# Expert routing moved into the tail of the FFN up-projection, with its scratch relocated and the last-group order on PE, ACT and DVE rearranged

A Trainium2 kernel in raw Bass, reviewed for correctness before it was run.

## The reference

~~~python
import numpy as np
import jax
import jax.numpy as jnp
def _softmax(x, axis=-1):
    return jax.nn.softmax(x, axis=axis)
def _gelu(x):
    return jax.nn.gelu(x, approximate=True)
def _silu(x):
    return jax.nn.silu(x)
def _sigmoid(x):
    return jax.nn.sigmoid(x)
def _layernorm(x, axis=-1, eps=1e-05):
    m = jnp.mean(x, axis=axis, keepdims=True)
    v = jnp.var(x, axis=axis, keepdims=True)
    return (x - m) / jnp.sqrt(v + eps)
def _scatter_add(tgt, idx, src, axis=0):
    return tgt.at[idx].add(src)
def _segment_sum(src, seg, n):
    return jax.ops.segment_sum(src, seg, n)
kernel_name = 'mk_macaron_d1_jaxref_r4_8f0a59'
def setup_inputs(seed: int=0):
    np.random.seed(seed)
    _w = jnp.asarray
    def _L0_attn_setup():
        import jax, jax.numpy as jnp
        import numpy as np
        B, S, H, R, L = (4, 512, 512, 512, 512)
        W_SCALE = 0.02
        def _reference_tuple_inner(x, w_f, w_i, w_v, w_q, w_ro, w_aux, w_up, w_gate, w_down, init_state):
            b, s, _ = x.shape
            f = jnp.tanh(jnp.einsum('bsh,hr->bsr', x, w_f))
            g = jax.nn.sigmoid(jnp.einsum('bsh,hr->bsr', x, w_i)) * jax.nn.silu(jnp.einsum('bsh,hr->bsr', x, w_v))
            def step(state, fg):
                ft, gt = fg
                state = ft * state + gt
                return (state, state)
            s0 = jnp.broadcast_to(init_state, (b, init_state.shape[0]))
            _, states = jax.lax.scan(step, s0, (jnp.swapaxes(f, 0, 1), jnp.swapaxes(g, 0, 1)))
            states = jnp.swapaxes(states, 0, 1)
            q = jnp.einsum('bsh,hr->bsr', x, w_q)
            readout = jax.nn.silu(q * states)
            local = jnp.einsum('bsl,lh->bsh', jnp.einsum('bsh,hl->bsl', x, w_up) * jax.nn.silu(jnp.einsum('bsh,hl->bsl', x, w_gate)), w_down)
            out = jnp.einsum('bsr,rh->bsh', readout, w_ro) + local
            aux_pred = jnp.einsum('bsr,rh->bsh', jax.nn.silu(states[:, :-1]), w_aux)
            aux_target = jax.lax.stop_gradient(x[:, 1:])
            aux_loss = jnp.mean((aux_pred - aux_target) ** 2)
            return (out, aux_loss)
        key = jax.random.key(seed)
        ks = jax.random.split(key, 11)
        w = lambda k, shp: jax.random.normal(k, shp, jnp.float32) * W_SCALE
        return {'x': jax.random.normal(ks[0], (B, S, H), jnp.float32), 'w_f': w(ks[1], (H, R)), 'w_i': w(ks[2], (H, R)), 'w_v': w(ks[3], (H, R)), 'w_q': w(ks[4], (H, R)), 'w_ro': w(ks[5], (R, H)), 'w_aux': w(ks[6], (R, H)), 'w_up': w(ks[7], (H, L)), 'w_gate': w(ks[8], (H, L)), 'w_down': w(ks[9], (L, H)), 'init_state': jnp.zeros((R,), jnp.float32)}
    _L0_attn_in = _L0_attn_setup()
    def _L0_ffn_setup():
        import jax, jax.numpy as jnp
        import numpy as np
        BS, SLEN, DIM = (2, 512, 512)
        HIDDEN = 352
        E = 8
        TOP_K = 2
        ROUTE_SCALE = 1.0
        def _grouped_swiglu(xr, w1, w2, w3, group_sizes):
            xb = xr.astype(jnp.bfloat16)
            w1t = jnp.swapaxes(w1, 1, 2).astype(jnp.bfloat16)
            w3t = jnp.swapaxes(w3, 1, 2).astype(jnp.bfloat16)
            w2t = jnp.swapaxes(w2, 1, 2).astype(jnp.bfloat16)
            h = jax.nn.silu(jax.lax.ragged_dot(xb, w1t, group_sizes))
            h = h * jax.lax.ragged_dot(xb, w3t, group_sizes)
            return jax.lax.ragged_dot(h, w2t, group_sizes).astype(xr.dtype)
        key = jax.random.key(seed)
        ks = jax.random.split(key, 9)
        s = 0.02
        return {'x': jax.random.normal(ks[0], (BS, SLEN, DIM), jnp.float32), 'gate_w': jax.random.normal(ks[1], (E, DIM), jnp.float32) * s, 'w1': jax.random.normal(ks[2], (E, HIDDEN, DIM), jnp.float32) * s, 'w2': jax.random.normal(ks[3], (E, DIM, HIDDEN), jnp.float32) * s, 'w3': jax.random.normal(ks[4], (E, HIDDEN, DIM), jnp.float32) * s, 'sw1': jax.random.normal(ks[5], (HIDDEN, DIM), jnp.float32) * s, 'sw2': jax.random.normal(ks[6], (DIM, HIDDEN), jnp.float32) * s, 'sw3': jax.random.normal(ks[7], (HIDDEN, DIM), jnp.float32) * s, 'expert_bias': jnp.zeros((E,), jnp.float32)}
    _L0_ffn_in = _L0_ffn_setup()
    _d = {'L0_attn_x': _L0_attn_in['x'], 'L0_attn_w_f': _L0_attn_in['w_f'], 'L0_attn_w_i': _L0_attn_in['w_i'], 'L0_attn_w_v': _L0_attn_in['w_v'], 'L0_attn_w_q': _L0_attn_in['w_q'], 'L0_attn_w_ro': _L0_attn_in['w_ro'], 'L0_attn_w_aux': _L0_attn_in['w_aux'], 'L0_attn_w_up': _L0_attn_in['w_up'], 'L0_attn_w_gate': _L0_attn_in['w_gate'], 'L0_attn_w_down': _L0_attn_in['w_down'], 'L0_attn_init_state': _L0_attn_in['init_state'], 'L0_ffn_gate_w': _L0_ffn_in['gate_w'], 'L0_ffn_w1': _L0_ffn_in['w1'], 'L0_ffn_w2': _L0_ffn_in['w2'], 'L0_ffn_w3': _L0_ffn_in['w3'], 'L0_ffn_sw1': _L0_ffn_in['sw1'], 'L0_ffn_sw2': _L0_ffn_in['sw2'], 'L0_ffn_sw3': _L0_ffn_in['sw3'], 'L0_ffn_expert_bias': _L0_ffn_in['expert_bias']}
    _x0 = _d['L0_attn_x']
    _d['L0_attn_x'] = jax.random.normal(jax.random.fold_in(jax.random.key(seed), 1), (2, 2048, 512), dtype=_x0.dtype)
    del _x0
    return _d
def reference(L0_attn_x, L0_attn_w_f, L0_attn_w_i, L0_attn_w_v, L0_attn_w_q, L0_attn_w_ro, L0_attn_w_aux, L0_attn_w_up, L0_attn_w_gate, L0_attn_w_down, L0_attn_init_state, L0_ffn_gate_w, L0_ffn_w1, L0_ffn_w2, L0_ffn_w3, L0_ffn_sw1, L0_ffn_sw2, L0_ffn_sw3, L0_ffn_expert_bias):
    def _L0_attn_ref(x, w_f, w_i, w_v, w_q, w_ro, w_aux, w_up, w_gate, w_down, init_state):
        import jax, jax.numpy as jnp
        import numpy as np
        B, S, H, R, L = (4, 512, 512, 512, 512)
        W_SCALE = 0.02
        def _reference_tuple_inner(x, w_f, w_i, w_v, w_q, w_ro, w_aux, w_up, w_gate, w_down, init_state):
            b, s, _ = x.shape
            f = jnp.tanh(jnp.einsum('bsh,hr->bsr', x, w_f))
            g = jax.nn.sigmoid(jnp.einsum('bsh,hr->bsr', x, w_i)) * jax.nn.silu(jnp.einsum('bsh,hr->bsr', x, w_v))
            def step(state, fg):
                ft, gt = fg
                state = ft * state + gt
                return (state, state)
            s0 = jnp.broadcast_to(init_state, (b, init_state.shape[0]))
            _, states = jax.lax.scan(step, s0, (jnp.swapaxes(f, 0, 1), jnp.swapaxes(g, 0, 1)))
            states = jnp.swapaxes(states, 0, 1)
            q = jnp.einsum('bsh,hr->bsr', x, w_q)
            readout = jax.nn.silu(q * states)
            local = jnp.einsum('bsl,lh->bsh', jnp.einsum('bsh,hl->bsl', x, w_up) * jax.nn.silu(jnp.einsum('bsh,hl->bsl', x, w_gate)), w_down)
            out = jnp.einsum('bsr,rh->bsh', readout, w_ro) + local
            aux_pred = jnp.einsum('bsr,rh->bsh', jax.nn.silu(states[:, :-1]), w_aux)
            aux_target = jax.lax.stop_gradient(x[:, 1:])
            aux_loss = jnp.mean((aux_pred - aux_target) ** 2)
            return (out, aux_loss)
        return _reference_tuple_inner(x, w_f, w_i, w_v, w_q, w_ro, w_aux, w_up, w_gate, w_down, init_state)[0]
    def _L0_ffn_ref(x, gate_w, w1, w2, w3, sw1, sw2, sw3, expert_bias):
        import jax, jax.numpy as jnp
        import numpy as np
        BS, SLEN, DIM = (2, 512, 512)
        HIDDEN = 352
        E = 8
        TOP_K = 2
        ROUTE_SCALE = 1.0
        def _grouped_swiglu(xr, w1, w2, w3, group_sizes):
            xb = xr.astype(jnp.bfloat16)
            w1t = jnp.swapaxes(w1, 1, 2).astype(jnp.bfloat16)
            w3t = jnp.swapaxes(w3, 1, 2).astype(jnp.bfloat16)
            w2t = jnp.swapaxes(w2, 1, 2).astype(jnp.bfloat16)
            h = jax.nn.silu(jax.lax.ragged_dot(xb, w1t, group_sizes))
            h = h * jax.lax.ragged_dot(xb, w3t, group_sizes)
            return jax.lax.ragged_dot(h, w2t, group_sizes).astype(xr.dtype)
        bs, slen, dim = x.shape
        xt = x.reshape(bs * slen, dim)
        scores = jax.nn.sigmoid((xt @ gate_w.T).astype(jnp.float32))
        _, sel = jax.lax.top_k(scores + expert_bias[None, :], TOP_K)
        top_scores = jnp.take_along_axis(scores, sel, axis=1) * ROUTE_SCALE
        sel_flat = sel.reshape(-1)
        num_tokens_per_expert = jnp.zeros((E,), jnp.int32).at[sel_flat].add(1)
        order = jnp.argsort(sel_flat, stable=True)
        scores_sorted = top_scores.reshape(-1)[order].astype(x.dtype)
        tok_idx = order // TOP_K
        routed_in = xt[tok_idx] * scores_sorted[:, None]
        routed_out = _grouped_swiglu(routed_in, w1, w2, w3, num_tokens_per_expert)
        shared = jax.nn.silu(xt @ sw1.T) * (xt @ sw3.T) @ sw2.T
        out = shared.at[tok_idx].add(routed_out)
        return out.reshape(bs, slen, dim)
    x = L0_attn_x
    x = x + 0.5 * _L0_ffn_ref(_layernorm(x, axis=-1), L0_ffn_gate_w, L0_ffn_w1, L0_ffn_w2, L0_ffn_w3, L0_ffn_sw1, L0_ffn_sw2, L0_ffn_sw3, L0_ffn_expert_bias)
    x = x + _L0_attn_ref(_layernorm(x, axis=-1), L0_attn_w_f, L0_attn_w_i, L0_attn_w_v, L0_attn_w_q, L0_attn_w_ro, L0_attn_w_aux, L0_attn_w_up, L0_attn_w_gate, L0_attn_w_down, L0_attn_init_state)
    x = x + 0.5 * _L0_ffn_ref(_layernorm(x, axis=-1), L0_ffn_gate_w, L0_ffn_w1, L0_ffn_w2, L0_ffn_w3, L0_ffn_sw1, L0_ffn_sw2, L0_ffn_sw3, L0_ffn_expert_bias)
    return x
_drawn_inputs = setup_inputs
def setup_inputs(seed=0):
    import zlib
    import numpy as np
    out = dict(_drawn_inputs(seed))
    spreads = {'L0_attn_init_state': (0.0, 2.0), 'L0_ffn_expert_bias': (0.0, 0.484)}
    factors = {'L0_attn_w_f': 8.0,
     'L0_attn_w_i': 8.0,
     'L0_attn_w_v': 4.225,
     'L0_attn_w_q': 4.139,
     'L0_attn_w_ro': 4.126,
     'L0_ffn_gate_w': 3.514,
     'L0_ffn_w1': 2.771,
     'L0_ffn_w2': 2.753,
     'L0_ffn_w3': 2.754,
     'L0_attn_w_up': 4.424,
     'L0_attn_w_gate': 4.352,
     'L0_attn_w_down': 4.406}
    for name, (base, spread) in spreads.items():
        noise = np.random.default_rng([zlib.crc32(name.encode()), seed]).standard_normal(out[name].shape)
        drawn = base * np.exp(spread * noise) if base else spread * noise
        out[name] = jnp.asarray(drawn.astype(out[name].dtype))
    for name, factor in factors.items():
        out[name] = (out[name] * factor).astype(out[name].dtype)
    return out
~~~

## The kernel before

This version passed the check below.

Parts that the change does not touch are left out, as marked.

~~~python
from contextlib import ExitStack
import numpy as np
import concourse.bass as bass
from concourse import mybir
ALU = mybir.AluOpType
ACT = mybir.ActivationFunctionType
F32 = mybir.dt.float32
F32R = mybir.dt.float32r
BF16 = mybir.dt.bfloat16
I32 = mybir.dt.int32
U32 = mybir.dt.uint32
AX = mybir.AxisListType.X
PE = mybir.EngineType.PE
P = 128
T = 4096
D = 512
KD = D // P
GT = 512
NG = T // GT
J = GT // P
NT = T // P
SEQ_G = NG // 2
E = 8
F = 352
FW = [128, 128, 96]
FP = 3 * P
EX1, EX3, EX2, EXN = 0, KD * F, 2 * KD * F, 2 * KD * F + 3 * D
ST = 2 * T // P + E
M = 8
EPS = 1e-5
FAR = -1e30
C_ID, C_TRI, C_ONE, C_REV, C_RST, C_THR, C_TIX, C_KEEP, C_MH = np.cumsum(
    [0, P, P, P, E, E * NT, 64, ST, NG]).tolist()
C_N = C_MH + J
def constants():
    c = np.zeros((P, C_N), np.float32)
    c[:, C_ID:C_ID + P] = np.eye(P)
    c[:, C_TRI:C_TRI + P] = np.triu(np.ones((P, P)), 1)
    c[:, C_ONE:C_ONE + P] = 1
    c[:, C_REV:C_REV + E] = E - np.arange(E)
    c[:, C_RST:C_RST + E * NT] = (np.arange(E * NT) % NT != 0)
# ... lines 42 to 46 left out
def need(eng, sem, count):
    if isinstance(count, int) and count <= 0:
        return
    eng.wait_ge(sem, count)
def need_after(eng, done, done_count, *waits):
    waits = [(s, c if isinstance(c, int) else eng.to_reg(c)) for s, c in waits]
    eng.wait_ge(done, done_count)
    for s, c in waits:
        need(eng, s, c)
def build(nc, x_d, w1g_d, w3_d, w2_d, ex_d, mats_d, init_d, bias_d, const_d, out_d):
    ctx = ExitStack()
    with ctx:
        sorted_d = nc.dram_tensor("sorted_rows", [ST * P, D], BF16).ap()
        expert_d = nc.dram_tensor("expert_rows", [ST * P, D], BF16).ap()
        resid_d = [nc.dram_tensor(f"resid{n}", [T, D], F32).ap() for n in range(2)]
        mid_d = nc.dram_tensor("after_recurrent", [T, D], F32).ap()
# ... lines 63 to 67 left out
        LOW, HIGH = 16512, 229368
        top = [LOW]
        def sb(name, shape, dt, at=None):
            size = 4 if dt in (F32, F32R, I32, U32) else 2
            for s in shape[1:]:
                size *= s
            off = top[0] if at is None else at
            t = nc.alloc_sbuf_tensor_at(name, shape, dt, offset=off)
            if at is None:
                top[0] += (size + 31) // 32 * 32
            return t
        cst = sb("cst", [P, C_N], F32)
        ident = cst[:, C_ID:C_ID + P]
        bias = sb("bias", [P, E], F32)
        init_in = sb("init_in", [P, KD], F32)
# ... lines 83 to 101 left out
        w3lo = sb("w3lo", [P, KD, F], F32R)
        sh2 = top[0]
        w2hi = sb("w2hi", [P, 3, D], F32R)
        w2lo = sb("w2lo", [P, 3, D], F32R)
        xg = [sb(f"xg{u}", [P, J, D], F32) for u in range(2)]
        xt = top[0]
        xthi = [sb(f"xthi{u}", [P, KD, GT], F32R) for u in range(2)]
        xtlo = [sb(f"xtlo{u}", [P, KD, GT], F32R) for u in range(2)]
        hid = top[0]
        hfull = sb("hfull", [P, NG, 3, GT], F32)
        lgT = sb("lgT", [E, GT], F32)
        logits = sb("logits", [P, NT, E], F32)
        ffn_top = top[0]
        o = hid + 3 * 6144
        w1raw = sb("w1raw", [P, KD, F + E], F32, o)
        w3raw = sb("w3raw", [P, KD, F], F32, o + 5760)
        w2raw = sb("w2raw", [P, 3, D], F32, o + 5760 + 5632)
        zeros = sb("zeros", [P, 8, D], BF16, o + 5760 + 5632 + 6144)
        assert o + 5760 + 5632 + 6144 <= sh2 + 6 * 16384 and o + 5760 + 5632 + 6144 + 8192 <= ffn_top
        hhi = [sb(f"hhi{u}", [P, 3, GT], F32R, xt + u * 12288) for u in range(2)]
        hlo = [sb(f"hlo{u}", [P, 3, GT], F32R, xt + u * 12288 + 6144) for u in range(2)]
        o = sh13
        xn_t = sb("xn_t", [P, 2, D], F32, o)
        xs = sb("xs", [P, 8, 2, D], BF16, o + 4096)
        assert o + 4096 + 16384 <= sh2
        o += 4096 + 8192
        r_sc = sb("r_sc", [P, NT, E], F32, o)
        r_b = sb("r_b", [P, NT, E], F32, o + 1024)
        r_oh = [sb(f"r_oh{k}", [P, NT, E], F32, o + 2048 + 1024 * k) for k in range(2)]
        r_t = sb("r_t", [P, NT, E], F32, o + 4096)
        r_m = sb("r_m", [P, E, NT], F32, o + 5120)
        r_s = sb("r_s", [P, E, NT], F32, o + 6144)
        r_in = sb("r_in", [P, E, NT], F32, o + 7168)
        r_cmp = sb("r_cmp", [P, 512], F32, o + 8192)
        assert o + 8192 + 2048 <= sh2
        o = sh13
        xst = sb("xst", [P, 2, 2, D], BF16, o)
        xsT = sb("xsT", [P, 2, KD, P], BF16, o + 4096)
        hs = sb("hs", [P, 2, F], F32, o + 6144)
        gb = sb("gb", [P, 2, F], BF16, o + 6144 + 2816)
        hT = sb("hT", [P, 2, 3, P], BF16, o + 6144 + 2816 + 1408)
        yb = sb("yb", [P, 2, 2, D], BF16, o + 11904)
        mraw = sb("mraw", [P, 3, D], F32, o + 16000)
        assert o + 16000 + 6144 <= sh2
        mhi = [sb(f"mhi{i}", [P, KD, D], F32R, sh2 + 16384 * i) for i in range(7)]
        mlo = [sb(f"mlo{i}", [P, KD, D], F32R, sh2 + 16384 * i + 8192) for i in range(7)]
        assert sh2 + 7 * 16384 <= HIGH and ffn_top <= HIGH, (sh2 + 7 * 16384, ffn_top, HIGH, base)
        mhi.append(sb("mhi7", [P, KD, D], F32R, base))
        mlo.append(sb("mlo7", [P, KD, D], F32R, base + 8192))
# ... lines 151 to 168 left out
        llo = sb("llo", [P, GT], F32R)
        assert top[0] <= sh2, (top[0], sh2)
        f_y = sb("f_y", [P, 4, 2, D], BF16, sh13)
        f_s = sb("f_s", [P, D], F32, sh13 + 8192)
        bank = [ctx.enter_context(nc.psum_tensor(f"bank{b}", [P, 512], F32)) for b in range(8)]
        def sem(name):
            return ctx.enter_context(nc.semaphore(name))
# ... lines 176 to 184 left out
        exp_in = sem("exp_in")
        xg_in = [sem(f"xg_in{u}") for u in range(2)]
        stat_ok = sem("stat_ok")
        mv_ok = sem("mv_ok")
# ... lines 189 to 197 left out
        lg_sb = sem("lg_sb")
        h_ok = sem("h_ok")
        lgT_ps = sem("lgT_ps")
        lg_ok = sem("lg_ok")
        sc_ok = sem("sc_ok")
        rt = sem("rt")
        picks_ok = sem("picks_ok")
        ranks_ps = sem("ranks_ps")
        pos_ok = sem("pos_ok")
        tile_e_ok = sem("tile_e_ok")
        hhi_ok = sem("hhi_ok")
        hlo_ok = sem("hlo_ok")
# ... lines 210 to 261 left out
        CO = [2, 0, 1]
        block = ctx.enter_context(nc.Block())
        @block.sync
        def _(sp):
            def load_group(n, g, u, free, free_count, count_src=None):
                g = sp.snap(g) if not isinstance(g, int) else g
                need(sp, free, free_count)
                sp.dma_start(xg[u][:], rows(src_d[n], g)).then_inc(xg_in[u], 16)
            def ffn(n):
                G = n * NG
# ... lines 272 to 300 left out
                NQ = ST // 2
                QB = n * NQ
# ... lines 303 to 319 left out
                for q in range(NQ - 3, NQ):
                    store_pair(q, q % 2, 2 * (QB + q + 1))
            sp.dma_start(cst[:], const_d).then_inc(cst_in, 16)
            sp.dma_start(bias[:], bias_d).then_inc(cst_in, 16)
            sp.dma_start(init_in[:], init_d).then_inc(cst_in, 16)
# ... lines 325 to 338 left out
            for u in range(2):
                sp.wait_ge(xr_out[u], 16 * NG)
                sp.dma_start(xg[u][:], rows(resid_d[1], u)).then_inc(xg_in[u], 16)
            def store_out(g, u, count):
                g = sp.snap(g) if not isinstance(g, int) else g
                need(sp, x1_ok, count)
                sp.dma_start(rows(out_d, g), xg[u][:]).then_inc(fin_out[u], 16)
            with sp.Fori(0, NG // 2 - 1) as it:
                for u in range(2):
                    store_out(it * 2 + u, u, it * 8 + (NT + J * (u + 1)))
                    g = sp.snap(it * 2 + u + 2)
                    need(sp, fin_out[u], it * 16 + 16)
                    sp.dma_start(xg[u][:], rows(resid_d[1], g)).then_inc(xg_in[u], 16)
            for u in range(2):
                store_out(NG - 2 + u, u, NT + J * (NG - 1 + u))
# ... lines 354 to 356 left out
        def _(pool):
# ... lines 358 to 363 left out
            def ffn(n, B):
                G = n * NG
# ... lines 366 to 376 left out
                K = n * NT
                def scatter(it, first):
                    for h in range(2):
# ... lines 380 to 383 left out
                        for s in range(4):
                            for k, ok in enumerate((xs0_ok, xs1_ok)):
                                need_after(pool, pos_ok, n + 1, (ok, it * 8 + (K + 4 * h + s + 1)),
                                           *([(idx_ok, it * 2 + (2 * n * (NT // 4) + h + 1))] if s + k == 0 else []))
                                nc.gpsimd.indirect_dma_start(sorted_d, bass.IndirectOffsetOnAxis(idx[:, h, s, k], 0),
                                                             xs[:, 4 * h + s, k], None).then_inc(scat[4 * h + s], 16)
# ... lines 390 to 405 left out
            NQ = (M - 1) * KD
# ... lines 407 to 419 left out
            def gather(dst, t, h, slots, used, idx_used, taken):
                need(pool, ysum_ok, idx_used)
                take_rows(t, h)
                for j in range(J):
                    need_after(pool, y_out[0], 16 * (ST // 4), *([(idx_ok, taken + 1)] if j == 0 else []),
                               *([(ysum_ok, used + (j - slots + 1))] if not isinstance(used, int)
                                 or used + j - slots + 1 > 0 else []))
                    for k in range(2):
                        nc.gpsimd.indirect_dma_start(dst[:, j % slots, k], None, expert_d,
# ... lines 429 to 451 left out
            with pool.Fori(1, NG // 2) as it:
                final_pair(it)
        @block.tensor
        def _(pe):
            def split_products(out, whi, wlo, xhi, xlo, first, last):
                nc.tensor.matmul(out, whi, xhi, start=first, stop=False)
                nc.tensor.matmul(out, whi, xlo, start=False, stop=False)
                return nc.tensor.matmul(out, wlo, xhi, start=False, stop=last)
            def ffn(n):
                G = n * NG
                def transpose_up(it, u, ks):
                    need(pe, xn_ok, it * 2 + (G + u + 1))
                    for k in ks:
                        need(pe, xlo_ok, it * 8 + (J * (G + u) + k - 1) if not isinstance(it, int)
                             else J * (G + 2 * it + u) + k - 1)
                        for j in range(J):
                            last = nc.tensor.transpose(bank[k % 2][:, j * P:(j + 1) * P],
                                                       xg[u][:, j, k * P:(k + 1) * P], ident)
                        last.then_inc(xT_ps, 1)
                def up_slice(it, u, ci):
                    c = CO[ci]
                    q = it * 6 + (3 * (G + u) + ci)
                    b = (u * 3 + ci) % 2
                    width = FW[c] + (E if c == 2 else 0)
                    for half, (whi, wlo, w, ok) in enumerate(((w1hi, w1lo, width, silu_ok), (w3hi, w3lo, FW[c], h_ok))):
                        need(pe, ok, q - 1)
                        if half == 0 and ci == 2:
                            need(pe, lg_sb, it * 2 + (G + u + 1))
                        out = bank[2 + 2 * half + b][0:w, :]
                        for k in range(KD):
                            sl = slice(c * P, c * P + w)
                            last = split_products(out, whi[:, k, sl], wlo[:, k, sl], xthi[u][:, k], xtlo[u][:, k],
                                                  k == 0, k == KD - 1)
                        last.then_inc(up_ps, 1)
                def up_pair(it, more):
                    for u in range(2):
                        ahead = more or u == 0
                        nit, nu = (it, 1) if u == 0 else (it + 1, 0)
                        need(pe, xlo_ok, it * 8 + 4 * (G + u + 1))
                        up_slice(it, u, 0)
                        if ahead:
                            transpose_up(nit, nu, (0, 1))
                        up_slice(it, u, 1)
                        need_after(pe, cst_in, 48, (lg_sb, it * 2 + (G + u + 1)), (lg_ok, it * 2 + (G + u)))
                        for j in range(J):
                            last = nc.tensor.transpose(bank[6][:, j * E:(j + 1) * E], lgT[:, j * P:(j + 1) * P],
                                                       ident[0:E, 0:E])
                        last.then_inc(lgT_ps, 1)
                        if ahead:
                            transpose_up(nit, nu, (2, 3))
                        up_slice(it, u, 2)
                if n == 1:
                    pe.wait_ge(mid_ok, NT)
                    pe.wait_ge(alo_ok, KD * NG)
                pe.wait_ge(cst_in, 48)
                transpose_up(0, 0, range(KD))
                pe.wait_ge(sh_lo_ok, 3 * n + 2)
                up_pair(0, True)
                with nc.Fori(1, NG // 2 - 1, engines=[PE], hint_back_edge=True) as it:
                    up_pair(it, True)
# ... lines 512 to 519 left out
                        if inside or u or n:
                            need(pe, xr_ok, m - 3)
                        for c in range(3):
                            w = FW[c]
                            tok = slice(j * P, (j + 1) * P)
                            last = split_products(bank[j][:], hhi[u][0:w, c, tok], hlo[u][0:w, c, tok],
                                                  w2hi[0:w, c], w2lo[0:w, c], c == 0, c == 2)
                        last.then_inc(dn_ps, 1)
                down_group(0, 0, False)
                pe.wait_ge(picks_ok, n + 1)
                pe.wait_ge(lg_ok, G + NG)
                nc.tensor.matmul(bank[6][:, 0:E * NT], cst[:, C_TRI:C_TRI + P], r_m[:].rearrange("p e t -> p (e t)"),
                                 start=True, stop=True)
                nc.tensor.matmul(bank[7][:, 0:E * NT], cst[:, C_ONE:C_ONE + P], r_m[:].rearrange("p e t -> p (e t)"),
                                 start=True, stop=True).then_inc(ranks_ps, 1)
                down_group(0, 1, False)
                with nc.Fori(1, NG // 2, engines=[PE], hint_back_edge=True) as it:
                    for u in range(2):
                        down_group(it, u, True)
                B = n * ST
                W = 8
                def ex_transpose(it, v):
                    s = (v // 2) % 2
                    need(pe, xst_in[s], it * (4 * W) + 16 * (n * (ST // 4) + 1 + v // 4))
                    need(pe, exT_ok, it * W + (B + v))
                    out = bank[6][:].bitcast(BF16)
                    for k in range(KD):
                        last = nc.tensor.transpose(out[:, k * P:(k + 1) * P], xst[:, s, v % 2, k * P:(k + 1) * P],
                                                   ident_b[:])
                    last.then_inc(exT_ps, 1)
                def expert(v):
                    return pe.snap(regs[v], min_val=0, max_val=(E - 1) * EXN)
                def ex_up(it, v):
# ... lines 553 to 557 left out
                    for k in range(KD):
                        for half, start in enumerate((EX1, EX3)):
                            last = nc.tensor.matmul(bank[2 * half + v % 2][:, 0:F], xsT[:, v % 2, k],
                                                    ew[:, bass.ds(e + (start + k * F), F)],
                                                    start=k == 0, stop=k == KD - 1)
                    last.then_inc(eu_ps, 1)
                def ex_down(it, v):
# ... lines 565 to 568 left out
                    for c in range(3):
                        w = FW[c]
                        last = nc.tensor.matmul(bank[4 + v % 2][:], hT[0:w, v % 2, c],
                                                ew[0:w, bass.ds(e + (EX2 + c * D), D)],
                                                start=c == 0, stop=c == 2)
                    last.then_inc(ed_ps, 1)
                def ex_htrans(it, v):
# ... lines 576 to 579 left out
                    for c in range(3):
                        w = FW[c]
                        last = nc.tensor.transpose(out[0:w, c * P:(c + 1) * P], gb[:, (v + 1) % 2, c * P:c * P + w],
                                                   ident_b[:])
                    last.then_inc(ehT_ps, 1)
                def ex_body(it, first, last):
# ... lines 586 to 589 left out
                    for v in range(W):
                        if not (last and v == W - 1):
                            ex_transpose(it, v + 1)
                        ex_up(it, v)
                        if not (first and v < 2):
                            ex_down(it, v)
                        if not (first and v < 1):
                            ex_htrans(it, v)
                pe.wait_ge(exp_in, 16 * E * (n + 1))
                pe.wait_ge(tile_e_ok, n + 1)
                pe.wait_ge(xr_ok, J * (G + NG))
                ex_transpose(0, 0)
# ... lines 602 to 614 left out
            KINDS = [tf_ok, ti_ok, sv_ok, qs_ok, sg_ok, lm_ok]
            def free_slot(g, s):
                if s < 4:
                    pe.wait_ge(alo_ok, g * KD + (s + 1))
                else:
                    c, kind = divmod(s - 4, 6)
                    pe.wait_ge(KINDS[kind], g * KD + (c + 1))
            def rec_transpose(g, prologue):
                need(pe, an_ok, g + 1)
                for k in range(KD):
                    if not prologue:
                        free_slot(g - 1, 24 + k)
                    for j in range(J):
                        last = nc.tensor.transpose(bank[k][:, j * P:(j + 1) * P], a_n[:, j, k * P:(k + 1) * P], ident)
                    last.then_inc(aT_ps, 1)
            def project(g, c):
                for kind in range(6):
                    s = 6 * c + kind
                    free_slot(g, s)
                    if isinstance(g, int) and g == 0 and c == 0:
                        pe.wait_ge(mhi_in, 16 * (M - 1))
                        pe.wait_ge(mlo_ok, KD * (kind + 1))
# ... lines 637 to 641 left out
            def out_slice(g, c, first):
                need(pe, rlo_ok, g * KD + (c + 1))
                need(pe, llo_ok, g * KD + (c + 1))
                if first and c == 0:
                    pe.wait_ge(mhi_in, 16 * M)
                    pe.wait_ge(mlo_ok, KD * (M - 1) + 1)
                for j in range(J):
                    if c == 0 and not first:
                        need(pe, mid_ok, (g - 1) * J + (j + 1))
                    tok = slice(j * P, (j + 1) * P)
# ... lines 652 to 679 left out
        def _(act):
            def ffn(n):
                G = n * NG
# ... lines 683 to 693 left out
                def up_pair(it, more):
                    for u in range(2):
                        ahead = more or u == 0
                        nit, nu = (it, 1) if u == 0 else (it + 1, 0)
                        silu_slice(it, u, 0)
                        need(act, lgT_ps, it * 2 + (G + u))
                        nc.scalar.copy(lgT[:], bank[2 + (u * 3) % 2][FW[2]:FW[2] + E, :]).then_inc(lg_sb, 1)
                        if ahead:
                            halves(nit, nu, (0, 1))
                        silu_slice(it, u, 1)
                        if ahead:
                            halves(nit, nu, (2, 3))
                        silu_slice(it, u, 2)
                def weight_high(hi, raw, arrived):
                    act.wait_ge(arrived, 16 * (n + 1))
                    nc.scalar.copy(hi[:], raw[:]).then_inc(sh_hi_ok, 1)
                nc.scalar.preload_act_table_set("silu_and_others")
                if n == 1:
                    act.wait_ge(mid_ok, NG * J)
# ... lines 713 to 726 left out
                    up_pair(it, True)
                up_pair(NG // 2 - 1, False)
                def high_half(it, u):
                    need(act, h_ok, it * 6 + 3 * (G + u + 1))
                    need(act, dn_ps, it * 8 + J * (G + u - 1) if not isinstance(it, int)
                         else (J * (G + 2 * it + u - 1) if it else 0))
                    src = hfull[:, bass.ds(it * 2 + u, 1)].rearrange("p a c t -> p (a c) t")
                    nc.scalar.copy(hhi[u][:, 0:2], src[:, 0:2]).then_inc(hhi_ok, 1)
                    nc.scalar.copy(hhi[u][0:FW[2], 2], src[0:FW[2], 2]).then_inc(hhi_ok, 1)
                def scaled(it, u):
                    for j in range(J):
                        t = it * 8 + (J * u + j)
                        need(act, scat[4 * u + j], it * 32 + 32 * (n * NT // 8))
                        need(act, xnt_ok, t + (n * NT + 1))
                        nc.scalar.mul(xs[:, 4 * u + j, 0], xn_t[:, j % 2], score[:, 0, bass.ds(t, 1)]).then_inc(xs0_ok, 1)
                        nc.scalar.mul(xs[:, 4 * u + j, 1], xn_t[:, j % 2], score[:, 1, bass.ds(t, 1)]).then_inc(xs1_ok, 1)
                act.wait_ge(up_ps, 6 * (G + NG))
                high_half(0, 0)
                high_half(0, 1)
                act.wait_ge(lg_ok, G + NG)
                nc.scalar.activation(r_sc[:], logits[:], ACT.Sigmoid).then_inc(sc_ok, 1)
                nc.scalar.preload_act_table_set("silu_and_others")
                def down_pair(it, more):
                    for u in range(2):
                        scaled(it, u)
                        if more:
                            high_half(it + 1, u)
                down_pair(0, True)
                with act.Fori(1, NG // 2 - 1) as it:
                    down_pair(it, True)
                down_pair(NG // 2 - 1, False)
                B = n * ST
                def ex_silu(it, v):
                    t = it * 4 + v
                    need(act, eu_ps, t + (B + 1))
                    need(act, g_ok, t + (B - 1))
                    nc.scalar.activation(hs[:, v % 2], bank[v % 2][:, 0:F], ACT.Silu).then_inc(hs_ok, 1)
# ... lines 764 to 770 left out
                def ex_four(it, first):
                    for v in range(4):
                        ex_silu(it, v)
                        if not (first and v < 2):
                            ex_out(it, v)
                ex_four(0, True)
# ... lines 777 to 787 left out
            def rec_slice(g, c, first):
                f = first and c == 0
                done = g * KD + c
                slots = g * 24 + 6 * c
# ... lines 792 to 809 left out
                if not f:
                    if c == 0:
                        act.wait_ge(row_ps, g * J)
                    else:
                        act.wait_ge(out_ps, g * (KD - 1) + c)
                nc.scalar.copy(rhi[:], rf[:]).then_inc(rhi_ok, 1)
# ... lines 816 to 829 left out
        def _(dve):
# ... lines 831 to 847 left out
            def ffn(n):
                G = n * NG
                B = 2 * NG * n
                def up_stats(it, u):
                    need(dve, xg_in[u], it * 16 + 16 * (n * NG + 1))
                    stats(xg[u], it * 8 + J * u, it * 2 + (B + u))
                def up_norm(it, u):
# ... lines 855 to 859 left out
                def low_halves(it, u, ks):
                    for k in ks:
                        need(dve, xhi_ok, it * 8 + (KD * (G + u) + k + 1))
                        nc.vector.tensor_tensor(xtlo[u][:, k], bank[k % 2][:], xthi[u][:, k].bitcast(F32),
                                                ALU.subtract).then_inc(xlo_ok, 1)
                def gated(it, u, ci):
                    c = CO[ci]
                    b = (u * 3 + ci) % 2
# ... lines 868 to 870 left out
                    h = hfull[0:FW[c], bass.ds(it * 2 + u, 1), c].rearrange("p a t -> p (a t)")
                    nc.vector.tensor_tensor(h, bank[4 + b][0:FW[c], :], h, ALU.mult).then_inc(h_ok, 1)
                def up_pair(it, more):
                    for u in range(2):
                        ahead = more or u == 0
                        nit, nu = (it, 1) if u == 0 else (it + 1, 0)
                        gated(it, u, 0)
                        if ahead:
                            low_halves(nit, nu, (0, 1))
                        gated(it, u, 1)
                        need(dve, lgT_ps, it * 2 + (G + u + 1))
                        nc.vector.tensor_copy(logits[:, bass.ds(it * 8 + J * u, J)].rearrange("p t e -> p (t e)"),
                                              bank[6][:, 0:J * E]).then_inc(lg_ok, 1)
                        if ahead:
                            low_halves(nit, nu, (2, 3))
                        if more:
                            up_stats(it + 1, u)
                        gated(it, u, 2)
                        if more:
                            up_norm(it + 1, u)
                up_stats(0, 0)
                up_norm(0, 0)
                def weight_low(lo, raw, hi, i):
                    dve.wait_ge(sh_hi_ok, 3 * n + i + 1)
                    nc.vector.tensor_tensor(lo[:], raw[:], hi[:].bitcast(F32), ALU.subtract).then_inc(sh_lo_ok, 1)
                weight_low(w1lo, w1raw, w1hi, 0)
                low_halves(0, 0, (0, 1))
# ... lines 898 to 905 left out
                up_pair(NG // 2 - 1, False)
                def low_half(it, u):
                    src = hfull[:, bass.ds(it * 2 + u, 1)].rearrange("p a c t -> p (a c) t")
                    need(dve, hhi_ok, it * 4 + (2 * (G + u) + 1))
                    nc.vector.tensor_tensor(hlo[u][:, 0:2], src[:, 0:2], hhi[u][:, 0:2].bitcast(F32),
                                            ALU.subtract).then_inc(hlo_ok, 1)
                    need(dve, hhi_ok, it * 4 + (2 * (G + u) + 2))
                    nc.vector.tensor_tensor(hlo[u][0:FW[2], 2], src[0:FW[2], 2], hhi[u][0:FW[2], 2].bitcast(F32),
                                            ALU.subtract).then_inc(hlo_ok, 1)
                dve.wait_ge(h_ok, 3 * (G + NG))
                low_half(0, 0)
                low_half(0, 1)
                tok = [P, NT, E]
                rev = cst[:, C_REV:C_REV + E].unsqueeze(1).to_broadcast(tok)
                best, first, pos_f = small[:, 0], small[:, 1], small[:, 2]
                cnt, tiles, ends, start = (small[:, 3, E * i:E * i + E] for i in range(4))
                dve.wait_ge(sc_ok, n + 1)
                chain(nc.vector.tensor_tensor(r_b[:], r_sc[:], bias[:].unsqueeze(1).to_broadcast(tok), ALU.add))
                for k in range(2):
                    chain(nc.vector.tensor_reduce(best, r_b[:], AX, ALU.max))
                    chain(nc.vector.tensor_tensor(r_t[:], r_b[:], best.unsqueeze(2).to_broadcast(tok), ALU.is_equal))
                    chain(nc.vector.tensor_tensor(r_t[:], r_t[:], rev, ALU.mult))
                    chain(nc.vector.tensor_reduce(first, r_t[:], AX, ALU.max))
                    chain(nc.vector.tensor_tensor(r_oh[k][:], rev, first.unsqueeze(2).to_broadcast(tok), ALU.is_equal))
                    if k == 0:
                        chain(nc.vector.scalar_tensor_tensor(r_b[:], r_oh[0][:], FAR, r_b[:], ALU.mult, ALU.add))
                nc.vector.tensor_tensor(r_m[:].rearrange("p e t -> p t e"), r_oh[0][:], r_oh[1][:],
                                        ALU.add).then_inc(picks_ok, 1)
                for k in range(2):
                    chain(nc.vector.tensor_tensor(r_t[:], r_oh[k][:], r_sc[:], ALU.mult))
                    chain(nc.vector.tensor_reduce(score[:, k], r_t[:], AX, ALU.add))
                K = n * NT
                def scale_tile(it, u, j):
                    t = it * 8 + (J * u + j)
                    need(dve, xs1_ok, t + (K - 1))
                    normalise(xn_t[:, j % 2], xg[u][:, j], j, t).then_inc(xnt_ok, 1)
                dve.wait_ge(xg_in[0], 16 * (n * NG + NG // 2 + 1))
                scale_tile(0, 0, 0)
                scale_tile(0, 0, 1)
                dve.wait_ge(ranks_ps, n + 1)
                flat = "p e t -> p (e t)"
                totals, before = bank[7][:, 0:E * NT], bank[6][:, 0:E * NT]
                chain(nc.vector.tensor_tensor_scan(r_in[:].rearrange(flat), cst[:, C_RST:C_RST + E * NT], totals,
                                                   0.0, ALU.mult, ALU.add))
                chain(nc.vector.tensor_tensor(r_s[:].rearrange(flat), r_in[:].rearrange(flat), totals, ALU.subtract))
                chain(nc.vector.tensor_tensor(r_s[:].rearrange(flat), before, r_s[:].rearrange(flat), ALU.add))
                chain(nc.vector.tensor_copy(cnt, r_in[:, :, NT - 1]))
                cmp = r_cmp[:].rearrange("p (e c) -> p e c", e=E)
                chain(nc.vector.tensor_tensor(cmp, cnt.unsqueeze(2).to_broadcast([P, E, 64]),
                                              cst[:, C_THR:C_THR + 64].unsqueeze(1).to_broadcast([P, E, 64]), ALU.is_gt))
                chain(nc.vector.tensor_reduce(tiles, cmp, AX, ALU.add))
                chain(nc.vector.tensor_tensor_scan(ends, cst[:, C_ONE:C_ONE + E], tiles, 0.0, ALU.mult, ALU.add))
                chain(nc.vector.tensor_tensor(start, ends, tiles, ALU.subtract))
                chain(nc.vector.scalar_tensor_tensor(r_s[:], start.unsqueeze(2).to_broadcast([P, E, NT]), float(P),
                                                     r_s[:], ALU.mult, ALU.add))
                for k in range(2):
                    chain(nc.vector.tensor_tensor(r_t[:], r_oh[k][:], r_s[:].rearrange("p e t -> p t e"), ALU.mult))
                    chain(nc.vector.tensor_reduce(pos_f, r_t[:], AX, ALU.add))
                    if k == 0:
                        chain(nc.vector.tensor_copy(pos[:, :, k], pos_f))
                nc.vector.tensor_copy(pos[:, :, 1], pos_f).then_inc(pos_ok, 1)
                cmp = r_cmp[:, 0:ST * (E - 1)].rearrange("p (t e) -> p t e", e=E - 1)
                chain(nc.vector.tensor_tensor(cmp, cst[:, C_TIX:C_TIX + ST].unsqueeze(2).to_broadcast([P, ST, E - 1]),
                                              ends[:, 0:E - 1].unsqueeze(1).to_broadcast([P, ST, E - 1]), ALU.is_ge))
                tile_f = r_t[:].rearrange("p t e -> p (t e)")[:, 0:ST]
                chain(nc.vector.tensor_reduce(tile_f, cmp, AX, ALU.add))
                nc.vector.tensor_scalar(tile_e[:], tile_f, float(EXN), None, ALU.mult).then_inc(tile_e_ok, 1)
                dve.wait_ge(tile_e_ok, n + 1)
                def down_tile(it, u, j, scaled=False):
                    t = it * 8 + (J * u + j)
                    if not scaled:
                        scale_tile(it, u, j)
                    need(dve, dn_ps, t + (K + 1))
                    nc.vector.scalar_tensor_tensor(xg[u][:, j], bank[j][:], 0.5, xg[u][:, j], ALU.mult,
                                                   ALU.add).then_inc(xr_ok, 1)
                def down_pair(it, more, begins=False):
                    for u in range(2):
                        need(dve, xg_in[u], it * 16 + 16 * (n * NG + NG // 2 + 1))
                        for j in range(J):
                            down_tile(it, u, j, begins and u == 0 and j < 2)
                        if more:
                            low_half(it + 1, u)
                down_pair(0, True, begins=True)
                with dve.Fori(1, NG // 2 - 1) as it:
                    down_pair(it, True)
                down_pair(NG // 2 - 1, False)
                EB = n * ST
                def ex_evac(it, v):
# ... lines 994 to 1010 left out
                def ex_four(it, first, last):
                    for v in range(4):
                        if not (last and v == 3):
                            ex_evac(it, v + 1)
                        ex_gated(it, v)
                        if not (first and v < 1):
                            ex_hevac(it, v)
                for s in range(8):
# ... lines 1019 to 1060 left out
            def rec_slice(g, c, first):
# ... lines 1062 to 1067 left out
                dve.wait_ge(tf_ok, done + 1)
                if not (first and c == 0):
                    dve.wait_ge(carry_ok, g * KD + c)
                nc.vector.tensor_tensor_scan(stt[:], tf[:], ti[:], carry[:, c:c + 1], ALU.mult,
                                             ALU.add).then_inc(scan_ok, 1)
                dve.wait_ge(scan_ok, done + 1)
                nc.vector.scalar_tensor_tensor(carry[:, c:c + 1], stt[:, GT - 1:GT],
                                               cst[:, bass.ds(C_KEEP + g, 1)],
                                               restart[:, bass.ds(g, 1), c], ALU.mult, ALU.add).then_inc(carry_ok, 1)
                dve.wait_ge(proj_ps, slots + 4)
# ... lines 1078 to 1132 left out
def kernel(L0_attn_x, L0_attn_w_f, L0_attn_w_i, L0_attn_w_v, L0_attn_w_q, L0_attn_w_ro, L0_attn_w_aux, L0_attn_w_up,
# ... lines 1134 to 1161 left out
    args = [nc.dram_tensor(f"in_{k}", a.shape, mybir.dt.from_np(a.dtype), kind="ExternalInput").ap()
            for k, a in arrays.items()]
    out = nc.dram_tensor("out_0", (T, D), F32, kind="ExternalOutput").ap()
# ... lines 1165 to 1168 left out
~~~

## The change

The router (sigmoid, top-2 picks, rank sums, positions) used to run after the up-projection, while PE mostly waited. This version starts it as soon as the last token group's logits exist, so that it overlaps that group's two remaining up slices. The routing scratch moves out of the weight and `xs` area into `xtlo[0]`, which the last group does not use, and `r_cmp` takes the space of `lgT`. The first two scaled tiles are also issued earlier, so that scatter starts sooner.

~~~diff
--- before.py
+++ after.py
@@ -123,18 +123,17 @@
         o = sh13
         xn_t = sb("xn_t", [P, 2, D], F32, o)
         xs = sb("xs", [P, 8, 2, D], BF16, o + 4096)
         assert o + 4096 + 16384 <= sh2
-        o += 4096 + 8192
+        o = xt + 16384
         r_sc = sb("r_sc", [P, NT, E], F32, o)
         r_b = sb("r_b", [P, NT, E], F32, o + 1024)
         r_oh = [sb(f"r_oh{k}", [P, NT, E], F32, o + 2048 + 1024 * k) for k in range(2)]
         r_t = sb("r_t", [P, NT, E], F32, o + 4096)
         r_m = sb("r_m", [P, E, NT], F32, o + 5120)
         r_s = sb("r_s", [P, E, NT], F32, o + 6144)
         r_in = sb("r_in", [P, E, NT], F32, o + 7168)
-        r_cmp = sb("r_cmp", [P, 512], F32, o + 8192)
-        assert o + 8192 + 2048 <= sh2
+        r_cmp = sb("r_cmp", [P, 512], F32, hid + NG * 6144)
         o = sh13
         xst = sb("xst", [P, 2, 2, D], BF16, o)
         xsT = sb("xsT", [P, 2, KD, P], BF16, o + 4096)
         hs = sb("hs", [P, 2, F], F32, o + 6144)
@@ -482,24 +481,34 @@
                             sl = slice(c * P, c * P + w)
                             last = split_products(out, whi[:, k, sl], wlo[:, k, sl], xthi[u][:, k], xtlo[u][:, k],
                                                   k == 0, k == KD - 1)
                         last.then_inc(up_ps, 1)
+                def rank_sums():
+                    pe.wait_ge(picks_ok, n + 1)
+                    pe.wait_ge(lg_ok, G + NG)
+                    nc.tensor.matmul(bank[6][:, 0:E * NT], cst[:, C_TRI:C_TRI + P],
+                                     r_m[:].rearrange("p e t -> p (e t)"), start=True, stop=True)
+                    nc.tensor.matmul(bank[7][:, 0:E * NT], cst[:, C_ONE:C_ONE + P],
+                                     r_m[:].rearrange("p e t -> p (e t)"), start=True, stop=True).then_inc(ranks_ps, 1)
                 def up_pair(it, more):
                     for u in range(2):
                         ahead = more or u == 0
                         nit, nu = (it, 1) if u == 0 else (it + 1, 0)
                         need(pe, xlo_ok, it * 8 + 4 * (G + u + 1))
                         up_slice(it, u, 0)
                         if ahead:
                             transpose_up(nit, nu, (0, 1))
-                        up_slice(it, u, 1)
+                            up_slice(it, u, 1)
                         need_after(pe, cst_in, 48, (lg_sb, it * 2 + (G + u + 1)), (lg_ok, it * 2 + (G + u)))
                         for j in range(J):
                             last = nc.tensor.transpose(bank[6][:, j * E:(j + 1) * E], lgT[:, j * P:(j + 1) * P],
                                                        ident[0:E, 0:E])
                         last.then_inc(lgT_ps, 1)
                         if ahead:
                             transpose_up(nit, nu, (2, 3))
+                        else:
+                            up_slice(it, u, 1)
+                            rank_sums()
                         up_slice(it, u, 2)
                 if n == 1:
                     pe.wait_ge(mid_ok, NT)
                     pe.wait_ge(alo_ok, KD * NG)
@@ -525,14 +534,8 @@
                             last = split_products(bank[j][:], hhi[u][0:w, c, tok], hlo[u][0:w, c, tok],
                                                   w2hi[0:w, c], w2lo[0:w, c], c == 0, c == 2)
                         last.then_inc(dn_ps, 1)
                 down_group(0, 0, False)
-                pe.wait_ge(picks_ok, n + 1)
-                pe.wait_ge(lg_ok, G + NG)
-                nc.tensor.matmul(bank[6][:, 0:E * NT], cst[:, C_TRI:C_TRI + P], r_m[:].rearrange("p e t -> p (e t)"),
-                                 start=True, stop=True)
-                nc.tensor.matmul(bank[7][:, 0:E * NT], cst[:, C_ONE:C_ONE + P], r_m[:].rearrange("p e t -> p (e t)"),
-                                 start=True, stop=True).then_inc(ranks_ps, 1)
                 down_group(0, 1, False)
                 with nc.Fori(1, NG // 2, engines=[PE], hint_back_edge=True) as it:
                     for u in range(2):
                         down_group(it, u, True)
@@ -699,8 +702,12 @@
                         need(act, lgT_ps, it * 2 + (G + u))
                         nc.scalar.copy(lgT[:], bank[2 + (u * 3) % 2][FW[2]:FW[2] + E, :]).then_inc(lg_sb, 1)
                         if ahead:
                             halves(nit, nu, (0, 1))
+                        else:
+                            act.wait_ge(lg_ok, G + NG)
+                            nc.scalar.activation(r_sc[:], logits[:], ACT.Sigmoid).then_inc(sc_ok, 1)
+                            nc.scalar.preload_act_table_set("silu_and_others")
                         silu_slice(it, u, 1)
                         if ahead:
                             halves(nit, nu, (2, 3))
                         silu_slice(it, u, 2)
@@ -732,27 +739,26 @@
                          else (J * (G + 2 * it + u - 1) if it else 0))
                     src = hfull[:, bass.ds(it * 2 + u, 1)].rearrange("p a c t -> p (a c) t")
                     nc.scalar.copy(hhi[u][:, 0:2], src[:, 0:2]).then_inc(hhi_ok, 1)
                     nc.scalar.copy(hhi[u][0:FW[2], 2], src[0:FW[2], 2]).then_inc(hhi_ok, 1)
-                def scaled(it, u):
-                    for j in range(J):
+                def scaled(it, u, js=range(J)):
+                    for j in js:
                         t = it * 8 + (J * u + j)
                         need(act, scat[4 * u + j], it * 32 + 32 * (n * NT // 8))
                         need(act, xnt_ok, t + (n * NT + 1))
                         nc.scalar.mul(xs[:, 4 * u + j, 0], xn_t[:, j % 2], score[:, 0, bass.ds(t, 1)]).then_inc(xs0_ok, 1)
                         nc.scalar.mul(xs[:, 4 * u + j, 1], xn_t[:, j % 2], score[:, 1, bass.ds(t, 1)]).then_inc(xs1_ok, 1)
                 act.wait_ge(up_ps, 6 * (G + NG))
                 high_half(0, 0)
+                scaled(0, 0, (0, 1))
+                act.wait_ge(tile_e_ok, n + 1)
                 high_half(0, 1)
-                act.wait_ge(lg_ok, G + NG)
-                nc.scalar.activation(r_sc[:], logits[:], ACT.Sigmoid).then_inc(sc_ok, 1)
-                nc.scalar.preload_act_table_set("silu_and_others")
-                def down_pair(it, more):
+                def down_pair(it, more, begins=False):
                     for u in range(2):
-                        scaled(it, u)
+                        scaled(it, u, (2, 3) if begins and u == 0 else range(J))
                         if more:
                             high_half(it + 1, u)
-                down_pair(0, True)
+                down_pair(0, True, begins=True)
                 with act.Fori(1, NG // 2 - 1) as it:
                     down_pair(it, True)
                 down_pair(NG // 2 - 1, False)
                 B = n * ST
@@ -876,17 +882,18 @@
                         nit, nu = (it, 1) if u == 0 else (it + 1, 0)
                         gated(it, u, 0)
                         if ahead:
                             low_halves(nit, nu, (0, 1))
-                        gated(it, u, 1)
+                            gated(it, u, 1)
                         need(dve, lgT_ps, it * 2 + (G + u + 1))
                         nc.vector.tensor_copy(logits[:, bass.ds(it * 8 + J * u, J)].rearrange("p t e -> p (t e)"),
                                               bank[6][:, 0:J * E]).then_inc(lg_ok, 1)
                         if ahead:
                             low_halves(nit, nu, (2, 3))
                         if more:
                             up_stats(it + 1, u)
-                        gated(it, u, 2)
+                        if ahead:
+                            gated(it, u, 2)
                         if more:
                             up_norm(it + 1, u)
                 up_stats(0, 0)
                 up_norm(0, 0)
@@ -911,11 +918,8 @@
                                             ALU.subtract).then_inc(hlo_ok, 1)
                     need(dve, hhi_ok, it * 4 + (2 * (G + u) + 2))
                     nc.vector.tensor_tensor(hlo[u][0:FW[2], 2], src[0:FW[2], 2], hhi[u][0:FW[2], 2].bitcast(F32),
                                             ALU.subtract).then_inc(hlo_ok, 1)
-                dve.wait_ge(h_ok, 3 * (G + NG))
-                low_half(0, 0)
-                low_half(0, 1)
                 tok = [P, NT, E]
                 rev = cst[:, C_REV:C_REV + E].unsqueeze(1).to_broadcast(tok)
                 best, first, pos_f = small[:, 0], small[:, 1], small[:, 2]
                 cnt, tiles, ends, start = (small[:, 3, E * i:E * i + E] for i in range(4))
@@ -933,16 +937,14 @@
                                         ALU.add).then_inc(picks_ok, 1)
                 for k in range(2):
                     chain(nc.vector.tensor_tensor(r_t[:], r_oh[k][:], r_sc[:], ALU.mult))
                     chain(nc.vector.tensor_reduce(score[:, k], r_t[:], AX, ALU.add))
+                gated(NG // 2 - 1, 1, 1)
                 K = n * NT
                 def scale_tile(it, u, j):
                     t = it * 8 + (J * u + j)
                     need(dve, xs1_ok, t + (K - 1))
                     normalise(xn_t[:, j % 2], xg[u][:, j], j, t).then_inc(xnt_ok, 1)
-                dve.wait_ge(xg_in[0], 16 * (n * NG + NG // 2 + 1))
-                scale_tile(0, 0, 0)
-                scale_tile(0, 0, 1)
                 dve.wait_ge(ranks_ps, n + 1)
                 flat = "p e t -> p (e t)"
                 totals, before = bank[7][:, 0:E * NT], bank[6][:, 0:E * NT]
                 chain(nc.vector.tensor_tensor_scan(r_in[:].rearrange(flat), cst[:, C_RST:C_RST + E * NT], totals,
@@ -963,15 +965,21 @@
                     chain(nc.vector.tensor_reduce(pos_f, r_t[:], AX, ALU.add))
                     if k == 0:
                         chain(nc.vector.tensor_copy(pos[:, :, k], pos_f))
                 nc.vector.tensor_copy(pos[:, :, 1], pos_f).then_inc(pos_ok, 1)
+                gated(NG // 2 - 1, 1, 2)
+                dve.wait_ge(xg_in[0], 16 * (n * NG + NG // 2 + 1))
+                scale_tile(0, 0, 0)
+                scale_tile(0, 0, 1)
+                low_half(0, 0)
                 cmp = r_cmp[:, 0:ST * (E - 1)].rearrange("p (t e) -> p t e", e=E - 1)
                 chain(nc.vector.tensor_tensor(cmp, cst[:, C_TIX:C_TIX + ST].unsqueeze(2).to_broadcast([P, ST, E - 1]),
                                               ends[:, 0:E - 1].unsqueeze(1).to_broadcast([P, ST, E - 1]), ALU.is_ge))
                 tile_f = r_t[:].rearrange("p t e -> p (t e)")[:, 0:ST]
                 chain(nc.vector.tensor_reduce(tile_f, cmp, AX, ALU.add))
                 nc.vector.tensor_scalar(tile_e[:], tile_f, float(EXN), None, ALU.mult).then_inc(tile_e_ok, 1)
                 dve.wait_ge(tile_e_ok, n + 1)
+                low_half(0, 1)
                 def down_tile(it, u, j, scaled=False):
                     t = it * 8 + (J * u + j)
                     if not scaled:
                         scale_tile(it, u, j)
~~~

## The check

The check is the build for the chip, then a run in the instruction-level simulator with its race detector on. The run must end, and the outputs must be finite and agree with the reference within bounds. The ways it can end:

A. it passes
B. a data race: two accesses to the same memory (SBUF, PSUM or DRAM) that nothing orders, a PSUM bank conflict among them
C. a semaphore race: a wait that different increments can meet, or an increment or clear that is not ordered with a wait and can change what the wait sees
D. deadlock or hang: instructions wait on each other for ever, whether the build finds the cycle, the simulator stops, or the run times out
E. NaN or inf turns up in an output or on the way
F. wrong values: finite, but they differ from the reference by more than the check allows
G. a read of memory that was never written or still holds another tile's data, or an access out of bounds
H. the build refuses the kernel: no space, an operand or instruction that the hardware rules do not allow, or a check of the builder such as low-precision accumulation
I. the chip stops the program with an error

## The review, before the run

**Scratch addresses (highest risk).**
- Relative to `xt`, `xthi[0]` and `xthi[1]` fill 0–16384, `xtlo[0]` 16384–24576 and `xtlo[1]` 24576–32768.
- The `r_*` tiles from `xt + 16384` end at 24576, so they cover exactly `xtlo[0]`. The last group has u=1 and reads only `xthi[1]` and `xtlo[1]`.
- PE's last read of `xtlo[0]` is in slice (3,0,2). It precedes the lgT transposes, then `lgT_ps`, the logits copy, `lg_ok` = G+8, and ACT's sigmoid into `r_sc`. This is ordered.

**Overlap with the down-projection operands.**
- `hhi[1]` is 12288–18432 and covers `r_sc` and `r_b`. `hlo[1]` is 18432–24576 and covers `r_oh` through `r_in`.
- ACT runs `act.wait_ge(tile_e_ok, n + 1)` before `high_half(0, 1)`. DVE runs `low_half(0, 1)` after its own wait on `tile_e_ok`.
- PE's read of `r_m` is covered by `dve.wait_ge(ranks_ps, n + 1)`.
- `hhi[0]` and `hlo[0]` end at 12288, so the early `low_half(0, 0)` touches no routing tile.

**`r_cmp` over `lgT`.**
- `hid + NG * 6144` is lgT's offset. The size is 2048 bytes, and `logits` starts right after it.
- DVE waited for `lgT_ps` G+8 before it writes. The next ACT write of lgT (n=1) follows ACT's wait on `tile_e_ok`.
- The second use needs 72·7 = 504 of 512 columns.

**Dropped `dve.wait_ge(h_ok, 3 * (G + NG))`.** This deserves the least trust. The Trainium skill's VectorE page says that program order alone does not make a same-engine read-after-write safe.
- `low_half` reads `hfull`, which DVE wrote, but it first waits on `hhi_ok`. ACT raised that after `need(act, h_ok, 3*(G+u+1))`, so the order survives through ACT.
- The old wait also showed PE that the silu reads of banks 2 and 3 were over. `gated(3,1,2)` has to wait for that silu and now precedes `low_half(0,0)`, so `hlo_ok` still carries the fact.
- `hlo[0]` overwrites `xthi`. ACT's `up_ps` wait at 6(G+NG) comes before `hhi_ok`, so this is ordered too.

**Weights under `xn_t` and `xs`.** DVE's first `scale_tile` follows `gated(3,1,2)`, which needs the last up product. ACT's `scaled` follows `up_ps` 6(G+NG). No routing tile lies under `xs` any more.

**Deadlock, last group.**
- PE: slice 0, lgT transposes (`lg_sb` G+8, `lg_ok` G+7), slice 1, rank sums (`picks_ok`), slice 2.
- ACT: silu 0, lgT copy, wait `lg_ok` G+8, sigmoid, silu 1, silu 2.
- DVE: gated 0, logits, picks, gated 1, `ranks_ps`, positions, gated 2.
- Slice 1 needs silu and h counts of 3G+21, complete after group 6. Slice 2 needs 3G+22, met by silu 0 and gated 0. `picks_ok` is raised before DVE blocks on gated 1 or on `ranks_ps`. There is no cycle.
- Afterwards `low_half(0,0)` needs only `high_half(0,0)`. ACT's `scaled(0,0,(0,1))` needs `xnt_ok` K+2, raised before the `tile_e` chain. `low_half(0,1)` then gets its `hhi_ok`.
- The SP loads behind `xg_in[0]` are not shown. `xg[0]` should be free once group 6 is transposed.

**Counts.** Only the last group has `ahead` false. It skips gated 1 and 2 in `up_pair`, and both are issued explicitly, so `h_ok` still gains 24 per FFN. `scaled` emits tiles (0,1), then (2,3), then 4–7, so the order of `xs0_ok` and `xs1_ok` is unchanged. `ranks_ps`, `sc_ok` and `tile_e_ok` each rise once per FFN.

**PSUM.** Rank sums write banks 6 and 7 after `lg_ok` G+NG. Slice 2 meanwhile uses banks 3 and 5, and down uses 0–3. Bank 6 returns only in `ex_transpose`, after `tile_e_ok`. No bank is shared by engines at the same time.

**Tables and numerics.** The silu set is preloaded again after the sigmoid. All arithmetic is the same. `ends` in `small` now lives across `normalise`, which should use only the stored statistics; its body is not shown.

Chances: A 86%, B 6%, C 1%, D 3%, E 0.5%, F 2%, G 1%, H 0.5%, I 0%.
Forecast: A.

## The result

The version passed the check.

## Which parts matter

Each of these was run through the same check:

- the change without its part at lines 486 to 502 (from `def up_pair(it, more):`) of the kernel before: deadlocked ("DeadlockException: Deadlock detected! / simulate(): machine quiescent with 56 timeline(s) still parked — deadlock: /   core 0 I-11377: parked on SemWait { wait: SyncWait { sync_type: semaphore, id: 130, ant_name: Some("ranks_ps"), wait_mode: sem_ge_imm, wait_value: Some(1), wait_reg: None }, receive_overhead_ns: 7 }")
- the change without its part at lines 745 to 880 (from `high_half(0, 1)`) of the kernel before: deadlocked ("DeadlockException: Deadlock detected! / simulate(): machine quiescent with 21 timeline(s) still parked — deadlock: /   core 0 I-11351: parked on SemWait { wait: SyncWait { sync_type: semaphore, id: 122, ant_name: Some("silu_ok"), wait_mode: sem_ge_imm, wait_value: Some(23), wait_reg: None }, receive_overhead_ns: 7 }")

## Why

The version passed the whole check, so the rearranged order ends, and the race detector reported nothing. Both runs with a part left out deadlocked.

**Order in the last group.** In the tail, ACT runs silu 0, the `lgT` copy, `act.wait_ge(lg_ok, G + NG)`, the sigmoid, then silu 1 and 2. In the code shown, the last count of that wait comes from DVE's logits copy for the same group. On DVE the copy therefore has to stand ahead of anything that needs silu 1, and the change arranges this by putting `gated(it, u, 1)` under `if ahead:`.

The run without lines 745 to 880 restored the unconditional `gated(it, u, 1)` before the copy. It stopped on `silu_ok` at 23. In the first FFN, groups 0 to 6 give 21 increments, so silu 0 of the last group is the 22nd and silu 1 the 23rd.
- In code order DVE stands at `gated` 1, with the logits copy behind it.
- ACT stands at its `lg_ok` wait, with silu 1 behind it.
- Each waits for what is queued behind the other.

The wait inside `gated` is among the lines left out. That the printed waiter is DVE is read from the count.

**Rank sums.** `rank_sums()` is called only in the `else` branch of PE's `up_pair`, and the old inline rank-sum matmuls before `down_group(0, 1, False)` are gone. The run without lines 486 to 502 had neither left, so `ranks_ps` never reached 1. This shows a missing producer; it does not test where the call may stand.

By code, PE reaches `picks_ok` after slice 1, and DVE raises it before its explicit `gated(NG // 2 - 1, 1, 1)`. Slice 2 stands behind `rank_sums()` on PE. An unguarded `gated(it, u, 2)` in DVE's `up_pair` would have stood before the picks and closed a similar cycle (not run).

**Scratch in `xtlo[0]`.** `o = xt + 16384` puts the routing tiles at 16384–24576 from `xt`, exactly `xtlo[0]`.
- The last group reads `xthi[1]` and `xtlo[1]`.
- PE's last products with `xtlo[0]` precede the `lgT` transposes. The chain `lgT_ps`, `lg_ok`, sigmoid follows them.

**Reuse by the down-projection.** `hhi[1]` covers `r_sc` and `r_b`; `hlo[1]` covers `r_oh` through `r_in`. DVE issues `low_half(0, 1)` only after `dve.wait_ge(tile_e_ok, n + 1)`.

For `hhi[1]`, ACT's own `tile_e_ok` wait comes on top of an order that already exists. `scaled(0, 0, (0, 1))` stands before it and waits for `xnt_ok`, which DVE raises after its last use of `r_sc` and `r_b`.

The wait does fix one thing: DVE may not move `low_half(0, 1)` above the `tile_e` computation. ACT's `high_half(0, 1)` stands behind `tile_e_ok`, and DVE would be waiting for its `hhi_ok` (not run).

**`r_cmp` over `lgT`.** Offset and size agree: `hid + NG * 6144`, 2048 bytes. DVE has waited for `lgT_ps` at G + 8, after PE's last transpose of `lgT`.

**The dropped `h_ok` wait.** `low_half` still waits for `hhi_ok`, which ACT raises after `need(act, h_ok, ...)`. For the first pair ACT has also waited for `up_ps` at 6(G + NG), so `hlo[0]` does not overwrite an `xthi[1]` that PE still reads.

**Not settled.** The left-out parts bundle several edits, and by code the second run stopped before ACT's `high_half` calls. No run shows whether the new `tile_e_ok` wait on ACT, or dropping the old `h_ok` wait on DVE, matters by itself. By code the `h_ok` wait could not stay at its old place: `gated` 1 and 2 of the last group, which raise its last two counts, now come later on DVE. No run shows that the new order is faster.

## On a chip

No chip run is shown, and neither is the time gained. The sigmoid and the reload of the silu set now stand before silu 1 and 2 of the last group; the Trainium skill's page "ScalarE: Activation LUTs" puts each switch to a different set at about 2.66 µs, so the overlap has to be measured. Bank collisions, which that skill's PSUM page says raise an error, are avoided as far as the shown code goes: DVE reads banks 6 and 7 while slice 2 writes banks 3 and 5.

## The review in hindsight

The forecast was right. The deciding step was the list of the last group by engine, ending in "`picks_ok` is raised before DVE blocks on gated 1 or on `ranks_ps`. There is no cycle." It placed the logits copy ahead of gated 1 on DVE, which is the order whose loss deadlocked one of the runs.

The review names ACT's `tile_e_ok` wait as standing before `high_half(0, 1)`, which is right. It does not mention that for `r_sc` and `r_b`, the only routing tiles under `hhi[1]`, the `xnt_ok` wait inside the preceding `scaled(0, 0, (0, 1))` already gives the order.

It named the dropped `h_ok` wait as the place of least trust and closed it through `hhi_ok`. No run tested that place alone.

## What to carry to other kernels

When work is pulled forward into a loop's tail, write each engine's tail as an ordered list and check that no wait's producer is queued, directly or through another engine, behind a wait that only a later instruction of the waiter can meet. A consumer left at its old place, ahead of a copy the other engine now needs, was enough to deadlock here. When a producer's call moves to another function, check that its semaphore is still raised as often as the waits count on; with no call left it never rises. For scratch placed in a dead buffer, compute the byte ranges against every earlier and later tenant and name the wait that covers each one.
